# A change to a kernel

A Trainium2 kernel in Tile. Each change is traced through the code before it is run; then its result is given, and at the end why.

## The inputs

From the reference program:

~~~python
kernel_name = 'mk_gnn_ffn_d1_gnn_r16_0cce89'
~~~

The reference program's inputs, by name, type and shape:

~~~text
x: float32 [3125, 256]
src: int32 [103125]
dst: int32 [103125]
edge_weight1: float32 [103125, 1]
L0_gnn_mW1: float32 [513, 256]
L0_gnn_mb1: float32 [256]
L0_gnn_ln_g: float32 [256]
L0_gnn_ln_b: float32 [256]
L0_gnn_mW2: float32 [256, 256]
L0_gnn_mb2: float32 [256]
L0_gnn_uW1: float32 [512, 256]
L0_gnn_ub1: float32 [256]
L0_gnn_uW2: float32 [256, 256]
L0_gnn_ub2: float32 [256]
L0_ffn_attention_mask: float32 [8, 1, 1, 256]
L0_ffn_wr: float32 [256, 1]
L0_ffn_br: float32 [1]
L0_ffn_w1: float32 [256, 1024]
L0_ffn_b1: float32 [1024]
L0_ffn_w2: float32 [1024, 256]
L0_ffn_b2: float32 [256]
~~~

## The kernel

This version passes the check below. Parts that the changes do not touch are left out, as marked.

~~~python
from contextlib import ExitStack
from itertools import chain
import concourse.bass as bass
import concourse.tile as tile
from concourse import mybir
from concourse._compat import with_exitstack
F32 = mybir.dt.float32
F16 = mybir.dt.float16
I16 = mybir.dt.int16
I32 = mybir.dt.int32
AF = mybir.ActivationFunctionType
ALU = mybir.AluOpType
PSUM = bass.MemoryType.PSUM
DRAM = bass.MemoryType.DRAM
# ... lines 15 to 28 stand in the diff
MAINR = NT * RPT
SPILLR = NS * JR
DUMP = MAINR + SPILLR
# ... lines 32 to 37 stand in the diff
    V = nc.vector
    c = 1 - 2.2e-4
    return [
        lambda: V.tensor_scalar(u.bitcast(I32), v.bitcast(I32), 0.5, float(0x1FBB4F2E - 2 * (1 << 23)),
                                op0=ALU.mult, op1=ALU.add),
        lambda: V.reciprocal(r, u),
        lambda: V.scalar_tensor_tensor(r, v, c / 16, r, op0=ALU.mult, op1=ALU.mult),
        lambda: V.scalar_tensor_tensor(u, u, c, r, op0=ALU.mult, op1=ALU.add),
        lambda: V.reciprocal(r, u),
        lambda: V.scalar_tensor_tensor(r, v, 4.0 / 16, r, op0=ALU.mult, op1=ALU.mult),
        lambda: V.tensor_add(u, u, r),
        lambda: V.reciprocal(r, u),
    ]
def rsqrt(nc, pool, v, P, n, nm):
# ... lines 52 to 58 left out
def constants(tc, g, cp):
    nc = tc.nc
    V = nc.vector
# ... lines 62 to 64 left out
    g.idf = cp.tile([128, 128], F32, name="idf")
    V.tensor_scalar(g.idf, ia, 0.0, None, op0=ALU.is_equal)
    g.idh = cp.tile([128, 128], F16, name="idh")
    V.tensor_copy(g.idh, g.idf)
    g.one = cp.tile([2, 128], F16, name="one")
# ... lines 70 to 73 left out
    pr = cp.tile([128, 2], F32, name="pr")
# ... lines 75 to 77 left out
    V.tensor_add(pr[:, 0:1], pr[:, 0:1], pr[:, 1:2])
    V.tensor_scalar(pr[:, 1:2], pr[:, 0:1], NBN + 0.5, -100.0, op0=ALU.is_gt, op1=ALU.mult)
    V.tensor_add(g.pid, pr[:, 0:1], pr[:, 1:2])
    g.ck = cp.tile([NB, 1], F32, name="ck")
    cb = cp.tile([NB, 1], F32, name="cb")
    iota(nc, g.ck, [[0, 1]], SOFF, -NBN)
    V.tensor_scalar(cb, g.ck, 0.0, None, op0=ALU.is_gt)
    V.tensor_add(g.ck, g.ck, cb)
def w2_prep(tc, g, cp, psum, mW2, mb2, ln_g, ln_b):
    nc = tc.nc
    V = nc.vector
    with tc.tile_pool(name="w2p", bufs=1) as p:
        w = p.tile([128, 2, 256], F32, name="w2w")
        nc.sync.dma_start(w, mW2.rearrange("(c p) n -> p c n", p=128))
# ... lines 92 to 110 stand in the diff
            V.tensor_sub(ws[:, c, :], ws[:, c, :], u)
# ... lines 112 to 118 stand in the diff
    V.tensor_sub(b, b, bh)
    V.tensor_scalar(b, b, g.idf[:2, 1:2], None, op0=ALU.mult)
    r = cp.tile([2, 256], F16, name=nm)
    V.tensor_scalar(r, bh, g.idf[:2, 0:1], None, op0=ALU.mult)
    V.tensor_add(r, r, b)
    return r
def node_prologue(tc, g, P, x, mW1, mb1, Bd, Ad, xhd, hTd):
    nc = tc.nc
    V = nc.vector
    c1, p, ps = P("npc", 1), P("np", 2), P("nps", 2, space=PSUM)
# ... lines 129 to 131 left out
    groups = [(0, 5), (5, 10), (10, 15), (15, 20), (20, 25)]
    nc.sync.dma_start(xa[:, 0:5], xv[:, 0:5])
    for a in range(2):
        nc.sync.dma_start(W[:, :, a], mW1[256 * a:256 * a + 256].rearrange("(c p) n -> p c n", p=128))
    for a, b in groups[1:]:
        nc.sync.dma_start(xa[:, a:b], xv[:, a:b])
    b1 = c1.tile([2, 256], F32, name="b1b")
    nc.sync.dma_start(b1, bass.AP(tensor=mb1.tensor, offset=mb1.offset, ap=[[0, 2], [1, 256]]))
    b1r = two_rows(nc.gpsimd, g, c1, c1, b1, "b1r")
    w = c1.tile([1, 256], F32, name="w1d")
    nc.sync.dma_start(w, mW1[512:513])
    wh = c1.tile([1, 2, 256], F16, name="w1h")
    nc.gpsimd.tensor_copy(wh[:, 0], w)
# ... lines 145 to 151 stand in the diff
    nb = c1.tile([125, 25], F32, name="nnb")
    r1 = c1.tile([125, 25], F32, name="nr1")
    r = c1.tile([125, 25], F32, name="nr")
    H, HT, AB = {}, {}, {}
    def stats(t):
        s6 = p.tile([125, 6], F32, name="s6")
        V.bn_stats(s6, xa[:, t])
        V.bn_aggr(st[:, t], s6)
        for a, b in groups:
            if b == t + 1:
                V.tensor_scalar(v[:, a:b], st[:, a:b, 1], EPS, None, op0=ALU.add)
                u = p.tile([125, 5], F32, name="nu")
                for f in rsqrt_steps(nc, v[:, a:b], u, r[:, a:b]):
# ... lines 165 to 173 left out
    for i in range(28):
        if 1 <= i <= 25:
            tp = ps.tile([128, 2, 125], F32, name="tp", bufs=1)
# ... lines 177 to 216 left out
    for e in range(2):
        nc.sync.dma_start(g.T[64 * e:64 * e + m, k], Ad[e, k * NBN:])
    yield
def mix(parts):
    end = max(n for _, n in parts)
    live = [[f, n / end, 0.0] for f, n in parts]
    while live:
        for x in live:
            x[2] += x[1]
            while x[2] >= 1 - 1e-6 and x[0] is not None:
                x[2] -= 1
                if next(x[0], mix) is mix:
                    x[0] = None
                else:
# ... lines 231 to 237 stand in the diff
    def __init__(self, tc, g, P, src, dst, d2, table):
        self.tc, self.g, self.table = tc, g, table
        self.src = src.rearrange("(p c) -> p c", p=LN)
        self.dst = dst.rearrange("(p c) -> p c", p=LN)
        self.d2 = d2.rearrange("(p c) o -> p (c o)", p=LN)
        nc = tc.nc
        V = nc.vector
        self.c1 = c1 = P("so_c", 1)
        self.w = P("so_w", 1)
        self.mk = P("so_mk", 2)
        self.oh = P("so_oh", 2)
        self.rc = P("so_rc", 2)
        self.A, self.scat, self.n = {}, [], 0
# ... lines 251 to 263 left out
        V.tensor_scalar(self.SL, g.ia, 0.0, None, op0=ALU.is_gt)
# ... lines 265 to 268 left out
        self.on = c1.tile([NB1, NB1], F32, name="on")
# ... lines 270 to 273 left out
        pi = c1.tile([128, NB], I32, name="pi")
        nc.gpsimd.iota(pi, pattern=[[-1, NB]], base=0, channel_multiplier=1)
        self.pat = c1.tile([128, NB], F16, name="pat")
        pt2 = c1.tile([128, NB], F16, name="pt2")
        V.tensor_scalar(self.pat, pi, 0.0, 64.0, op0=ALU.is_equal, op1=ALU.mult)
        V.tensor_scalar(pt2, pi, 64.0, None, op0=ALU.is_equal)
# ... lines 280 to 286 stand in the diff
        R = len(ROUNDS)
        self.kb = c1.tile([NB1, NS], F32, name="kb")
        self.cap = c1.tile([NB1, 1], F32, name="cap")
        self.bst = c1.tile([NB1, R], F32, name="bst")
# ... lines 291 to 293 left out
        iota(nc, kd, [[JR, NS]], DUMP, 0)
        iota(nc, kp[:, 0:1], [[0, 1]], 0, 1)
        V.tensor_scalar(kp[:, 1:2], kp[:, 0:1], float(NB), None, op0=ALU.is_equal)
        V.tensor_scalar(kp[:, 2:3], kp[:, 0:1], float(NB - 1), None, op0=ALU.is_equal)
        V.tensor_sub(kd, kd, self.kb)
        V.scalar_tensor_tensor(self.kb, kd, kp[:, 1:2], self.kb, op0=ALU.mult, op1=ALU.add)
        V.tensor_scalar(self.cap, kp[:, 2:3], float((CAPL - CAP) * RPT), float(CAPR), op0=ALU.mult, op1=ALU.add)
# ... lines 301 to 308 left out
    def psum(self, i):
        return self.pl.tile([128, 512], F32, name="so%d" % i, bufs=self.nbuf[i])
    def prefix(self, x, n, nm):
        V = self.tc.nc.vector
# ... lines 313 to 320 left out
    def slots_len(self, rho):
        return 2 * ((NB + 1) // 2) + 17
    def slots(self, rho):
        g, nc = self.g, self.tc.nc
        V, w = nc.vector, self.w
        s0, s1 = ROUNDS[rho]
        NB1 = NB + 1
        ns = s1 - s0
        C = ns * SC
        ec = min(EC, s1 * SC) - s0 * SC
        cs = slice(s0 * SC, s0 * SC + ec)
        psum = self.psum
# ... lines 333 to 341 left out
        F = a["F"] = w.tile([LN, 4, C], F16, name="fld", bufs=2)
# ... lines 343 to 371 left out
        S = lambda nm: w.tile([NB1, ns], F32, name=nm)
        r = S("r")
        V.tensor_scalar(r, inc[:, :, SC - 1], 1.0 / RUN, (RUN - 1.0) / RUN - 0.375, op0=ALU.mult, op1=ALU.add)
        V.tensor_scalar(r, r, MAGIC, MAGIC, op0=ALU.add, op1=ALU.subtract)
# ... lines 376 to 384 left out
        ST = w.tile([128, C], F16, name="ST")
# ... lines 386 to 390 left out
        V.tensor_scalar(q, q, MAGIC, MAGIC, op0=ALU.add, op1=ALU.subtract)
# ... lines 392 to 394 left out
        V.tensor_tensor(self.car[:, 0:1], self.car[:, 0:1], self.bst[:, rho:rho + 1], op=ALU.max)
        pre = S("pre")
        inr = self.prefix(r, ns, "pr")
        V.tensor_sub(pre, inr, r)
        V.tensor_scalar(pre, pre, self.car[:, 0:1], None, op0=ALU.add)
        V.tensor_add(self.car[:, 0:1], self.car[:, 0:1], inr[:, ns - 1:ns])
        room = S("room")
        V.tensor_scalar(room, pre, self.cap, -1.0, op0=ALU.subtract, op1=ALU.mult)
        V.tensor_scalar(room, room, 0.0, None, op0=ALU.max)
        V.tensor_tensor(room, room, r, op=ALU.min)
        yield
        sr = S("sr")
        V.tensor_sub(sr, r, room)
        ins = self.prefix(sr, ns, "sq")
# ... lines 409 to 415 stand in the diff
        V.tensor_sub(l1, l1, ro)
        V.tensor_add(room, ro, room)
        V.tensor_copy(brk[64:64 + NB], room[:NB])
        V.tensor_sub(l2, ins, sr)
        yield
        V.tensor_scalar(l2, l2, sp[:, 1, 0:1], float(MAINR), op0=ALU.add, op1=ALU.add)
        V.tensor_scalar(l2, l2, self.car[:, 1:2], None, op0=ALU.add)
        V.tensor_sub(l2, l2, room)
# ... lines 424 to 436 stand in the diff
        V.scalar_tensor_tensor(DD[:, :, 1], dh, -128.0, dd, op0=ALU.mult, op1=ALU.add)
        yield
        m = w.tile([LN, C], F32, name="m")
        V.memset(m, float(RUN * JR))
        RQ = []
        for k in range(0, NB + 1, 2):
            ks = range(k, min(k + 2, NB))
            ms = [mk(i) for i in ks]
            for mm, R in RQ:
                V.copy_predicated(m, mm.bitcast(I16), R)
            Rt = psum(1).rearrange("p (h c) -> p h c", h=2)
# ... lines 448 to 454 stand in the diff
        V.tensor_tensor(F[:, 2, :ec], srci[:, :ec], t[:, :ec], op=ALU.add)
        V.tensor_scalar(F[:, 3, :ec], dsti[:, :ec], -float(DOFF), None, op0=ALU.add)
        nc.scalar.copy(F[:, 0, :ec], d2f[:, :ec])
        V.tensor_sub(F[:, 1, :ec], d2f[:, :ec], F[:, 0, :ec])
        yield
        mi, ti = srci, dsti
        lo = a["lo"] = w.tile([LN, C], F16, name="lo", bufs=2)
        co = a["co"] = w.tile([LN, C], F16, name="co", bufs=2)
        V.tensor_copy(mi, m)
        V.tensor_scalar(ti, mi, 2, 127, op0=ALU.logical_shift_right, op1=ALU.bitwise_and)
        V.tensor_copy(lo, ti)
        yield
# ... lines 467 to 472 stand in the diff
        self.tc.nc.vector.tensor_scalar(m, bn, float(k), None, op0=ALU.is_equal)
        return m
    def place_len(self, rho):
        s0, s1 = ROUNDS[rho]
        return 10 * (s1 - s0) + 11
    def place(self, rho):
        tc, nc = self.tc, self.tc.nc
        V = nc.vector
        s0, s1 = ROUNDS[rho]
        ns = s1 - s0
        a = self.A[rho]
        F, lo, co = a["F"], a["lo"], a["co"]
        def half(c0):
            sl = slice(c0, c0 + HC)
            LO = self.oh.tile([LN, 128, HC], F16, name="LO")
            CO = self.oh.tile([LN, 32, HC], F16, name="CO")
            VV = self.oh.tile([LN, 4, 32, HC], F16, name="VV")
            for h in range(2):
                hs = slice(64 * h, 64 * h + 64)
                V.tensor_tensor(LO[:, hs], self.iL[:LN, hs], lo[:, None, sl].to_broadcast([LN, 64, HC]), op=ALU.is_equal)
                if h == 0:
                    yield
            V.tensor_tensor(CO, self.iL[:LN, :32], co[:, None, sl].to_broadcast([LN, 32, HC]), op=ALU.is_equal)
            yield
            for i in range(0, 4, 2):
                V.tensor_tensor(VV[:, i:i + 2], CO[:, None].to_broadcast([LN, 2, 32, HC]),
                                F[:, i:i + 2, None, sl].to_broadcast([LN, 2, 32, HC]), op=ALU.mult)
                if i == 0:
                    yield
            return LO, VV
        def mm(pp, LO, VV, h):
            ps = pp[:, :128].rearrange("p (f c) -> p f c", f=4)
# ... lines 505 to 511 stand in the diff
            for h in range(8):
                nc.tensor.matmul(pd[:, h], cm[:, h * 128:(h + 1) * 128], a["DD"][:, s, :], start=True, stop=True)
            rec = self.rc.tile([128, 32, 4], F16, name="rec", bufs=3)
            nc.scalar.copy(rec, pp[:, :128].rearrange("p (f c) -> p c f", f=4))
            yield
            dx = self.rc.tile([128, 8], F32, name="dx")
            di = self.rc.tile([128, 8], I32, name="di", bufs=3)
# ... lines 519 to 521 left out
        def build():
            pend = None
            for s in range(ns):
# ... lines 525 to 544 left out
        for _ in build():
            yield
        while self.scat:
            yield
    def scatter(self, apart=False):
        if self.scat:
            nc, tc = self.tc.nc, self.tc
            di, rec, h = self.scat.pop(0)
            if not apart:
                nc.gpsimd.memset(self.gap, 0.0)
            i = nc.gpsimd.indirect_dma_start(
                out=self.table, out_offset=bass.IndirectOffsetOnAxis(ap=di[:, h:h + 1], axis=0),
                in_=rec[:, RUN * h:RUN * h + RUN].rearrange("p i w -> p (i w)"), in_offset=None)
            if self.n:
                tc.declare_no_dep(i.ins, group="scatter", reason="distinct rows")
            self.n += 1
            tc.add_to_no_dep_group("scatter", i.ins)
# ... lines 562 to 573 stand in the diff
    a, al = BAND[b] * RPT, (NB - 1) * CAPR + BANDL[b] * RPT
    nc.sync.dma_start(bl[:NB - 1].rearrange("k s f -> k (s f)"),
                      so.table[:(NB - 1) * CAPR].rearrange("(k r) w -> k (r w)", k=NB - 1)[:, a * w:(a + n * RPT) * w])
    nc.sync.dma_start(bl[NB - 1:NB].rearrange("k s f -> k (s f)"),
# ... lines 578 to 590 stand in the diff
        V.tensor_scalar(pln[:, 0, s], bl[:, s, 2], g.ck, None, op0=ALU.add)
        nc.scalar.copy(pln[:, 1:3, s], bl[:, s, 0:2].rearrange("k s f -> k f s"))
        tpt = so.psum(0).bitcast(F16)
        tp = tpt[:, :128].rearrange("p (f k) -> p f k", f=2)[:, :, :NB]
# ... lines 595 to 624 stand in the diff
                self.groups.append((b, a, e - a, a - t0, len(self.pairs)))
                for j in range(a, e, 2):
                    assert j + 1 < e
                    self.pairs.append((y, j - a, j))
# ... lines 629 to 634 stand in the diff
        d = self.G[y] = {}
        x = d["x"] = self.po.tile([128, 1024], F16, name="x")
        pl = self.B[b][0][0:1, o * 128:(o + n) * 128]
        nc.sync.dma_start(x[:, :n * 128], bass.AP(tensor=pl.tensor, offset=pl.offset, ap=[[0, 128], [1, n * 128]]))
    def onehot_t(self, y):
        nc, g = self.nc, self.g
        b, a, n, o, _ = self.groups[y]
        d = self.G[y]
        ot = d["ot"] = self.po.tile([128, 1024], F16, name="ot", bufs=3)
        nc.vector.tensor_scalar(ot[:, :n * 128], d.pop("x")[:, :n * 128], g.pid, None, op0=ALU.is_equal)
        pl = self.B[b][0][1:3, o * 128:(o + n) * 128]
        nc.sync.dma_start(ot[62:64, :n * 128], pl)
        nc.sync.dma_start(ot[126:128, :n * 128], pl)
    def onehot(self, q):
        y, j0, _ = self.pairs[q]
        b, a, n, o, _ = self.groups[y]
        k = min(4, n - j0)
        of = self.po.tile([128, 4, 64], F32, name="of", bufs=3)
# ... lines 653 to 656 left out
    def half(self, q):
        y, j0, _ = self.pairs[q]
        return j0 % 4 == 0, j0 % 4 == 2 or j0 + 2 == self.groups[y][2]
    def pre(self, q):
        y, j0, a = self.pairs[q]
# ... lines 662 to 666 left out
        self.Q[q] = dict(pre=pre)
    def gather(self, q):
        nc, e = self.nc, self.Q[q]
        y, j0, _ = self.pairs[q]
        b, a, n, o, _ = self.groups[y]
        s = e["s"] = self.p.tile([128, 2, 256], F32, name="s", bufs=15)
        nc.scalar.copy(s, e.pop("pre"))
        for j in range(2):
            c = o + j0 + j
            nc.gpsimd.indirect_dma_start(out=s[:, j], out_offset=None, in_=self.Bd,
                                         in_offset=bass.IndirectOffsetOnAxis(ap=self.B[b][2][:, c:c + 1], axis=0),
                                         compute_op=ALU.add)
            self.so.scatter(True)
            if len(self.so.scat) > 8:
                self.so.scatter()
    def silu1(self, q):
# ... lines 683 to 739 stand in the diff
            for c in range(2):
                nc.tensor.matmul(y[:, j], zt[:, 1, c], g.Wh[:, c], start=False, stop=(c == 1))
# ... lines 742 to 785 stand in the diff
        def beside(final=False):
            nonlocal quota
            if final:
                self.so.scatter()
            for i in range(len(side)):
                gen, rate, credit = side[i]
                credit += rate
                while credit >= 1 or final:
                    if final:
                        self.so.scatter()
                    credit -= 1
                    if next(gen, self) is self:
                        credit, gen = -1e9, None
                        break
                side[i] = (gen, rate, credit)
            side[:] = [x for x in side if x[0] is not None]
        for q in range(-LX, self.NP + 6):
            if q in starts:
                if side: print("burst", q, side)
# ... lines 805 to 810 stand in the diff
            if y is not None:
                self.X(y)
            done = do(self.aggr, q - 2) or []
            do(self.mm2, q)
            do(self.pre, q + L0)
# ... lines 816 to 833 stand in the diff
            for st, k in outq:
                if st == 1:
                    self.out2(*k)
                    nxtq.append((2, k))
            outq = nxtq + [(0, k) for k in done]
            y = self.starts.get(q + LX - 3)
            if y is not None:
# ... lines 841 to 848 stand in the diff
        assert not outq and not self.rsq and not side
def spill(tc, g, nrows, table, Td, Bd, aT, mW1):
    nc = tc.nc
    V = nc.vector
    with tc.tile_pool(name="sp0", bufs=1) as p0:
        nf = p0.tile([1, 1], F32, name="nf")
        ni = p0.tile([1, 1], I32, name="ni")
        V.tensor_scalar(nf, nrows, RUN / 128.0, 0.5 - RUN / 256.0, op0=ALU.mult, op1=ALU.add)
        V.tensor_scalar(nf, nf, MAGIC, MAGIC, op0=ALU.add, op1=ALU.subtract)
        V.tensor_copy(ni, nf)
        n = nc.values_load(ni, min_val=0, max_val=SPILLR * RUN // 128)
        with tc.If(n > 0), ExitStack() as ex:
            P = lambda nm, b, **kw: ex.enter_context(tc.tile_pool(name=nm, bufs=b, **kw))
# ... lines 862 to 870 left out
            with tc.For_i(0, n, 1) as i:
                R = p.tile([128, 4], F16, name="R")
# ... lines 873 to 890 left out
                gb = p.tile([128, 256], F32, name="gb")
# ... lines 892 to 900 left out
                st = p.tile([128, 6], F32, name="st")
                mv = p.tile([128, 2], F32, name="mv")
                v = p.tile([128, 1], F32, name="v")
                V.bn_stats(st, s)
                V.bn_aggr(mv, st)
                V.tensor_scalar(v, mv[:, 1:2], EPS, None, op0=ALU.add)
# ... lines 907 to 909 left out
                zt = ps.tile([128, 2, 128], F32, name="zt")
                for c in range(2):
                    nc.tensor.transpose(zt[:, c], z[:, c * 128:(c + 1) * 128], g.idf)
                zh = p.tile([128, 2, 128], F16, name="zh")
                zl = p.tile([128, 2, 128], F16, name="zl")
# ... lines 915 to 921 stand in the diff
                m = p.tile([128, 256], F32, name="m")
                nc.scalar.activation(m, y, AF.Silu)
                oh = p.tile([128, N], F32, name="oh")
                V.tensor_scalar(oh, io, f[:, 5:6], None, op0=ALU.is_equal)
                for c in range(2):
                    for o in range(0, N, 500):
                        k = min(500, N - o)
                        pa = ps.tile([128, 500], F32, name="pa", bufs=2)
                        nc.tensor.matmul(pa[:, :k], m[:, c * 128:(c + 1) * 128], oh[:, o:o + k], start=True, stop=True)
                        V.tensor_add(aT[:, c, o:o + k], aT[:, c, o:o + k], pa[:, :k])
def split16(nc, pool, src, shape, nm):
# ... lines 933 to 937 left out
def node_epilogue(tc, g, aT, exh, hTd, xhd, out, uW1, ub1, uW2, ub2, wr, br, w1, b1, w2, b2):
    nc = tc.nc
    V = nc.vector
    blocks = [(b * 4, 4) for b in range(6)] + [(24, 1)]
    with ExitStack() as ex:
        P = lambda n, b, **kw: ex.enter_context(tc.tile_pool(name=n, bufs=b, **kw))
        c1 = P("ep_c", 1)
# ... lines 945 to 954 left out
        nc.sync.dma_start(wrb, bass.AP(tensor=wr.tensor, offset=wr.offset, ap=[[0, 125], [1, 256]]))
        brb = c1.tile([125, 1], F32, name="brb")
        nc.sync.dma_start(brb, bass.AP(tensor=br.tensor, offset=br.offset, ap=[[0, 125], [1, 1]]))
        fb1 = c1.tile([128, 8], F32, name="fb1")
        nc.sync.dma_start(fb1, b1.rearrange("(c p) -> p c", p=128))
        with tc.tile_pool(name="ep_w", bufs=1) as pw:
# ... lines 961 to 972 left out
        one = c1.tile([1, 128], F16, name="one")
        V.memset(one, 1.0)
        before = c1.tile([125, 125], F32, name="before")
        V.tensor_scalar(before, g.ia[:125, :125], 0.0, None, op0=ALU.is_lt)
        pst, pp = P("ep_st", 2), P("ep_ps", 1, space=PSUM)
        p = exh.enter_context(tc.tile_pool(name="ep_p", bufs=2, side="right"))
        for bt, nt in blocks:
# ... lines 980 to 991 left out
            st = pst.tile([125, 4, 2], F32, name="st")
# ... lines 993 to 1004 left out
            for j in range(nt):
# ... lines 1006 to 1011 left out
                tp = pp.tile([128, 2, 125], F32, name="tp", bufs=2)
# ... lines 1013 to 1017 left out
        V.tensor_scalar(wt, wt, brb, None, op0=ALU.add)
        wrow = c1.tile([125, 25, 125], F32, name="wrow")
        for t0 in range(0, 25, 4):
            n = min(4, 25 - t0)
            tp = pp.tile([125, 4, 125], F32, name="tp", bufs=2)
# ... lines 1023 to 1042 left out
        for bt, nt in blocks:
            n0, n = bt * 125, nt * 125
            hh = p.tile([128, 8, 500], F16, name="hh")
            hl = p.tile([128, 8, 500], F16, name="hl")
# ... lines 1047 to 1074 left out
def gnn_ffn_kernel(ctx, tc, x, src, dst, edge_weight1, mW1, mb1, ln_g, ln_b, mW2, mb2, uW1, ub1, uW2, ub2,
                   wr, br, w1, b1, w2, b2, out):
    nc = tc.nc
    g = Kit()
    pools = lambda ex, **d: lambda n, b, **kw: ex.enter_context(tc.tile_pool(name=n, bufs=b, **{**d, **kw}))
    cp = pools(ctx)("cp", 1)
    dr = pools(ctx)("dr", 1, space=DRAM)
    table = dr.tile([NROWS, 4 * RUN], F16, name="table")
    Bd = dr.tile([N, 256], F32, name="Bd")
    xhd = dr.tile([N, 256], F32, name="xhd")
    Ad = dr.tile([2, N, 256], F16, name="Ad")
    hTd = dr.tile([128, 2, N], F32, name="hTd")
# ... lines 1087 to 1134 stand in the diff
        "L0_gnn_mb2", "L0_gnn_uW1", "L0_gnn_ub1", "L0_gnn_uW2", "L0_gnn_ub2", "L0_ffn_wr", "L0_ffn_br", "L0_ffn_w1",
        "L0_ffn_b1", "L0_ffn_w2", "L0_ffn_b2"]
_OUTS = [((N, D), "float32")]
def kernel(**inputs):
# ... lines 1139 to 1145 left out
    for name in _INS:
        a = _np.ascontiguousarray(inputs[name])
        arrays[f"in_{name}_dram"] = a
        args.append(nc.dram_tensor(f"in_{name}_dram", a.shape, _mybir.dt.from_np(a.dtype), kind="ExternalInput").ap())
    for i, (shape, dtype) in enumerate(_OUTS):
        dt = _mybir.dt.from_np(_np.dtype(dtype))
        args.append(nc.dram_tensor(f"out_{i}_dram", shape, dt, kind="ExternalOutput").ap())
# ... lines 1153 to 1156 left out
~~~

## The check

Each version is built for the chip and then run in the instruction-level simulator with its race detector on. The run must end, and the outputs must be finite and agree with the reference within bounds. A version can fail by a data race, a semaphore race, a deadlock, NaN or inf, wrong values, a read of memory that it has not written, or a refusal by the build. The simulator fills memory that was never written with NaN and refuses most reads of bytes that still belong to an earlier tile. Tile gives a tile its slot at its first write; tiles of one tag take their slots in the order in which the code first writes them, while other ready work may be reordered; a deadlock over slots is found when the kernel is built. The race detector takes semaphore waits and drains, with what follows from them, as order. Queue order serves between TensorE's matmuls and transposes, except in the row-tile case below; on another engine it does not order a compute instruction's write after an earlier compute instruction's read, whatever the distance. It also counts as data races, when nothing orders them, two engines on one PSUM bank and 32-partition quadrant, reads included; two matmuls from different row tiles of one tiling mode into one bank and quadrant; and two Pool instructions in which different Q7 cores both read or both write the same 16 partitions, the cores being counted from each operand's start partition. A wait on an engine's compute instruction covers its earlier compute instructions. Most reads of SBUF or PSUM bytes last written under another tensor's name are refused, padding included.

## Change 1, to the kernel above

~~~diff
--- before.py
+++ after.py
@@ -15,14 +15,16 @@
 N, D, E = 3125, 256, 103125
 EPS = 1e-5
 KK = 1561
-NBN, NB = 62, 51
-CAP, CAPL = 17, 8
+NBN, NB = 61, 52
+HB = NB // 2
+CAP, CAPL = 17, 7
 NT = CAP * (NB - 1) + CAPL
+SR = 64 + NB
 LN, EC = 125, 825
 SC, NS, HC = 30, 28, 15
 ROUNDS = [(0, 4), (4, 12), (12, 20), (20, 28)]
 BAND = [0, 2, 7, 12, CAP]
-BANDL = [0, 0, 2, 4, CAPL]
+BANDL = [0, 2, 3, 4, CAPL]
 RUN, JR = 4, 1024
 RPT = 128 // RUN
 CAPR = CAP * RPT
@@ -32,6 +34,7 @@
 NROWS = DUMP + NS * JR
 MAGIC = 12582912.0
 SOFF, DOFF = 25 * NBN, 1562
+SCALE = 4.0
 class Kit:
     pass
 def rsqrt_steps(nc, v, u, r):
@@ -92,19 +95,19 @@
         gb = p.tile([128, 2, 2], F32, name="w2g")
         nc.scalar.dma_start(gb[:, :, 0], ln_g.rearrange("(c p) -> p c", p=128))
         nc.scalar.dma_start(gb[:, :, 1], ln_b.rearrange("(c p) -> p c", p=128))
-        b2 = p.tile([2, 256], F32, name="w2b")
-        nc.scalar.dma_start(b2, bass.AP(tensor=mb2.tensor, offset=mb2.offset, ap=[[0, 2], [1, 256]]))
+        b2 = p.tile([128, 256], F32, name="w2b")
+        nc.scalar.dma_start(b2, bass.AP(tensor=mb2.tensor, offset=mb2.offset, ap=[[0, 128], [1, 256]]))
         on = p.tile([128, 128], F32, name="w2on")
         V.memset(on, 1.0 / 256)
         ws = p.tile([128, 2, 256], F32, name="w2s")
         for c in range(2):
             V.tensor_scalar(ws[:, c, :], w[:, c, :], gb[:, c, 0:1], None, op0=ALU.mult)
         u = psum(1).rearrange("p (h n) -> p h n", h=2)
-        bc, u = u[:2, 1], u[:, 0]
+        bc, u = u[:, 1], u[:, 0]
         for c in range(2):
             nc.tensor.matmul(u, on, ws[:, c, :], start=(c == 0), stop=(c == 1))
         for c in range(2):
-            nc.tensor.matmul(bc, gb[:, c, 1:2].to_broadcast([128, 2]), w[:, c, :], start=(c == 0), stop=(c == 1))
+            nc.tensor.matmul(bc, gb[:, c, 1:2].to_broadcast([128, 128]), w[:, c, :], start=(c == 0), stop=(c == 1))
         g.Wh = cp.tile([128, 2, 256], F16, name="Wh")
         g.Wl = cp.tile([128, 2, 256], F16, name="Wl")
         for c in range(2):
@@ -112,7 +115,17 @@
         V.tensor_copy(g.Wh, ws)
         V.tensor_sub(g.Wl, ws, g.Wh)
         V.tensor_add(b2, bc, b2)
-        g.bc = two_rows(nc.vector, g, p, cp, b2, "bc")
+        pm = p.tile([128, 2], F32, name="w2m")
+        V.tensor_add(pm[:, 0:1], g.idf[:, 1:2], g.idf[:, 33:34])
+        V.tensor_add(pm[:, 1:2], g.idf[:, 65:66], g.idf[:, 97:98])
+        V.tensor_add(pm[:, 0:1], pm[:, 0:1], pm[:, 1:2])
+        V.tensor_scalar(pm[:, 1:2], pm[:, 0:1], -1.0, 1.0, op0=ALU.mult, op1=ALU.add)
+        bh = p.tile([128, 256], F16, name="w2bh")
+        V.tensor_copy(bh, b2)
+        V.tensor_sub(b2, b2, bh)
+        V.tensor_scalar(b2, b2, pm[:, 0:1], None, op0=ALU.mult)
+        g.bc = cp.tile([128, 256], F16, name="bc")
+        V.scalar_tensor_tensor(g.bc, bh, pm[:, 1:2], b2, op0=ALU.mult, op1=ALU.add)
 def two_rows(V, g, p, cp, b, nm):
     bh = p.tile([2, 256], F16, name=nm + "h")
     V.tensor_copy(bh, b)
@@ -145,7 +158,7 @@
     nc.gpsimd.tensor_sub(wh[:, 1], w, wh[:, 0])
     nc.gpsimd.memset(g.T[:, NB - 1], 0.0)
     for i in range(2):
-        for o in (62, 63):
+        for o in range(NBN, 64):
             nc.sync.dma_start(g.T[64 * i + o:64 * i + o + 1], wh[:, i:i + 1, :].to_broadcast([1, NB, 256]))
     st = c1.tile([125, 25, 2], F32, name="nst")
     v = c1.tile([125, 25], F32, name="nv")
@@ -231,7 +244,7 @@
                     yield
         live = [x for x in live if x[0] is not None]
 def until(so, rho):
-    while "co" not in so.A.get(rho, ()):
+    while "ok" not in so.A.get(rho, ()):
         yield
     yield
 class Sort:
@@ -280,7 +293,7 @@
         V.tensor_add(self.pat, self.pat, pt2)
         self.iL = c1.tile([128, 128, HC], F16, name="iL")
         iota(nc, self.iL, [[1, 128], [0, HC]], 0, 0)
-        self.iJ = c1.tile([116, JR], F16, name="iJ")
+        self.iJ = c1.tile([SR, JR], F16, name="iJ")
         iota(nc, self.iJ, [[1, JR]], 0, 0)
         self.jj = c1.tile([128, 8], F32, name="jj")
         iota(nc, self.jj, [[128, 8]], 0, 1)
@@ -409,7 +422,7 @@
         nc.tensor.matmul(sp[:, 1, 0:1], self.U, ins[:, ns - 1:ns], start=True, stop=True)
         nc.tensor.matmul(sp[:, 2, 0:1], self.on, ins[:, ns - 1:ns], start=True, stop=True)
         l1, l2 = S("l1"), S("l2_")
-        brk = a["brk"] = w.tile([116, ns], F32, name="brk", bufs=2)
+        brk = a["brk"] = w.tile([SR, ns], F32, name="brk", bufs=2)
         V.memset(brk, 1.0e6)
         V.tensor_copy(brk[:NB1], ro)
         V.tensor_add(l1, self.kb[:, s0:s1], pre)
@@ -424,13 +437,13 @@
         V.tensor_add(self.car[:, 1:2], self.car[:, 1:2], sp[:, 2, 0:1])
         nc.tensor.matmul(sp[:, 3], g.idf[:NB1, :NB1], l1, start=True, stop=False)
         nc.tensor.matmul(sp[:, 3], self.nsh, l2, start=False, stop=True)
-        dd = w.tile([116, ns], F32, name="dd")
+        dd = w.tile([SR, ns], F32, name="dd")
         V.memset(dd, 0.0)
         yield
         V.tensor_copy(dd[:NB1], sp[:, 3])
         V.tensor_sub(dd[64:64 + NB], l2[:NB], l1[:NB])
-        DD = a["DD"] = w.tile([116, ns, 2], F16, name="DD", bufs=2)
-        dh = w.tile([116, ns], F32, name="dh")
+        DD = a["DD"] = w.tile([SR, ns, 2], F16, name="DD", bufs=2)
+        dh = w.tile([SR, ns], F32, name="dh")
         V.tensor_scalar(dh, dd, 1.0 / 128, MAGIC, op0=ALU.mult, op1=ALU.add)
         V.tensor_scalar(dh, dh, MAGIC, None, op0=ALU.subtract)
         V.tensor_copy(DD[:, :, 0], dh)
@@ -448,7 +461,7 @@
             RQ = [(mm, Rt[:LN, i % 2, :C]) for i, mm in zip(ks, ms)]
             for i, (mm, R) in zip(ks, RQ):
                 nc.tensor.matmul(R, self.SL[:LN, :LN], mm, start=True, stop=False)
-                nc.tensor.matmul(R, self.pat[:115, i:i + 1].to_broadcast([115, LN]), ST[:115], start=False, stop=True)
+                nc.tensor.matmul(R, self.pat[:SR, i:i + 1].to_broadcast([SR, LN]), ST[:SR], start=False, stop=True)
             yield
         for mm, R in RQ:
             V.copy_predicated(m, mm.bitcast(I16), R)
@@ -467,6 +480,7 @@
         V.tensor_scalar(ti, mi, 9, 2, op0=ALU.logical_shift_right, op1=ALU.logical_shift_left)
         V.tensor_scalar(mi, mi, 3, None, op0=ALU.bitwise_and)
         V.tensor_add(co, ti, mi)
+        a["ok"] = True
         yield
     def mask(self, bn, k, C):
         m = self.mk.tile([LN, C], F16, name="mk", bufs=4)
@@ -505,7 +519,7 @@
             for c in range(HC):
                 nc.tensor.matmul(ps, LO[:, :, c], VV[:, :, :, c], start=(h == 0 and c == 0), stop=(h == 1 and c == HC - 1))
         def finish(s, pp):
-            cm = self.rc.tile([116, JR], F16, name="cm")
+            cm = self.rc.tile([SR, JR], F16, name="cm")
             V.tensor_scalar(cm, self.iJ, a["brk"][:, s:s + 1], None, op0=ALU.is_ge)
             yield
             pd = pp[:, 128:144].rearrange("p (h w) -> p h w", h=8)
@@ -562,12 +576,18 @@
 def band_tiles(b, k):
     T = BAND if k < NB - 1 else BANDL
     return T[b + 1] - T[b]
+def band_order(b):
+    n = band_tiles(b, 0)
+    r = [(k, t) for p in range(HB - 1) for t in range(n) for k in (p, p + HB)]
+    return r + [(k, t) for k in (HB - 1, NB - 1) for t in range(band_tiles(b, k))]
 def load_len(b):
     return 2 + band_tiles(b, 0)
-def load(tc, g, so, pb, dr, b, B):
+def load(tc, g, so, pb, pr, dr, b, B):
     nc = tc.nc
     V = nc.vector
-    n = band_tiles(b, 0)
+    n, nl = band_tiles(b, 0), band_tiles(b, NB - 1)
+    nt = n * (NB - 1) + nl
+    H = HB - 1
     w = RUN * 4
     nm = max(band_tiles(i, 0) for i in range(len(ROUNDS)))
     bl = pb.tile([NB, nm * 128, 4], F16, name="bl")[:, :n * 128]
@@ -578,13 +598,20 @@
                       so.table[al:al + n * RPT].rearrange("(k r) w -> k (r w)", k=1))
     yield
     pln = pb.tile([NB, 3, nm * 128], F16, name="pl")[:, :, :n * 128]
-    Rs = pb.tile([128, NB, n], F16, name="Rs%d" % b)
-    Rd = pb.tile([128, NB, n], I32, name="Rd%d" % b)
-    planes = dr.tile([3, NB * n * 128], F16, name="planes%d" % b)
+    Rs = pr.tile([128, nt], F16, name="Rs%d" % b)
+    Rd = pr.tile([128, nt], I32, name="Rd%d" % b)
+    planes = dr.tile([3, nt * 128], F16, name="planes%d" % b)
+    pv = planes[:, :2 * H * n * 128].rearrange("f (p t a s) -> a f p t s", p=H, t=n, a=2)
     for t in range(n + 1):
         if t:
-            V.tensor_copy(Rs[:, :, t - 1], tp[:, 0])
-            V.tensor_scalar(Rd[:, :, t - 1], tp[:, 1], float(DOFF), None, op0=ALU.add)
+            V.tensor_copy(Rs[:, :2 * H * n].rearrange("q (p t a) -> q t a p", p=H, t=n)[:, t - 1],
+                          tp[:, 0].rearrange("q (a p) -> q a p", a=2)[:, :, :H])
+            V.tensor_scalar(Rd[:, :2 * H * n].rearrange("q (p t a) -> q t a p", p=H, t=n)[:, t - 1],
+                            tp[:, 1].rearrange("q (a p) -> q a p", a=2)[:, :, :H], float(DOFF), None, op0=ALU.add)
+            for k, o, m in ((H, 2 * H * n, n), (NB - 1, (2 * H + 1) * n, nl)):
+                if t - 1 < m:
+                    V.tensor_copy(Rs[:, o + t - 1:o + t], tp[:, 0, k:k + 1])
+                    V.tensor_scalar(Rd[:, o + t - 1:o + t], tp[:, 1, k:k + 1], float(DOFF), None, op0=ALU.add)
         if t == n:
             break
         s = slice(t * 128, t * 128 + 128)
@@ -595,30 +622,39 @@
         nc.tensor.transpose(tp[:, 1], bl[:, s, 3], g.idh[:NB, :NB])
         nc.tensor.transpose(tp[:, 0], pln[:, 0, s], g.idh[:NB, :NB])
         if t == n - 1:
-            nc.sync.dma_start(planes.rearrange("f (k s) -> k f s", k=NB), pln)
-        yield
-    B[b] = (planes, Rs.rearrange("p k t -> p (k t)"), Rd.rearrange("p k t -> p (k t)"))
+            for f in range(3):
+                for i in range(2):
+                    nc.sync.dma_start(pv[i, f], pln[i * HB:i * HB + H, f].rearrange("p (t s) -> p t s", t=n))
+            o = 2 * H * n * 128
+            nc.sync.dma_start(planes[:, o:o + n * 128].rearrange("f (k s) -> k f s", k=1), pln[H:HB])
+            if nl:
+                nc.sync.dma_start(planes[:, o + n * 128:].rearrange("f (k s) -> k f s", k=1), pln[NB - 1:NB, :, :nl * 128])
+        yield
+    B[b] = (planes, Rs, Rd)
     yield
 class Pipe:
     L0, L1, LZ = 18, 13, 6
     LX = 23
-    def __init__(self, tc, g, so, P, Bd, aT, B):
-        self.tc, self.nc, self.g, self.so, self.Bd, self.aT, self.B = tc, tc.nc, g, so, Bd, aT, B
+    RG = 8
+    def __init__(self, tc, g, so, P, Bd, B):
+        self.tc, self.nc, self.g, self.so, self.Bd, self.B = tc, tc.nc, g, so, Bd, B
         self.po = P("ml_o", 2)
         self.p = P("ml_p", 2)
         self.pst = P("ml_st", 3)
+        c = P("ml_c", 1)
         self.pp = P("ps_pre", 1, space=PSUM)
         self.py = P("ps_y", 2, space=PSUM)
         self.pa = P("ps_a", 2, space=PSUM)
-        self.bank = P("ps_t", 1, space=PSUM).tile([128, 2, 256], F32, name="bank")
-        self.G, self.Q, self.rsq, self.AG = {}, {}, [], {}
+        self.ag = c.tile([128, HB, 256], F32, name="agg")
+        self.sb = [c.tile([128, 2 * self.RG, 32], F16, name="sb%d" % i) for i in range(2)]
+        for t in self.sb:
+            self.nc.gpsimd.memset(t, 0.0)
+        self.G, self.Q, self.S, self.rsq, self.AG = {}, {}, {}, [], {}
         self.T, self.pairs, self.groups, self.first = [], [], [], []
         for b in range(len(ROUNDS)):
             t0 = len(self.T)
             self.first.append((len(self.pairs), len(self.groups)))
-            for k in range(NB):
-                n = band_tiles(b, k)
-                self.T += [(b, k, t, n) for t in range(n)]
+            self.T += [(b, k, t, band_tiles(b, k)) for k, t in band_order(b)]
             for a in range(t0, len(self.T), 8):
                 e = min(a + 8, len(self.T))
                 y = len(self.groups)
@@ -629,6 +665,8 @@
         assert len(self.T) == NT
         self.NP = len(self.pairs)
         self.starts = {x[4]: y for y, x in enumerate(self.groups)}
+    def band(self, q):
+        return self.groups[self.pairs[q][0]][0]
     def X(self, y):
         nc = self.nc
         b, a, n, o, _ = self.groups[y]
@@ -683,57 +721,65 @@
         s = self.Q[q]["s"]
         self.nc.scalar.activation(s, s, AF.Silu)
     def stats(self, q):
-        y, j0, _ = self.pairs[q]
-        if j0 == 0:
-            self.G[y]["st"] = self.pst.tile([128, 4, 2, 3], F32, name="st")
-        self.nc.vector.bn_stats(self.G[y]["st"][:, j0 // 2].rearrange("p a b -> p (a b)"),
+        z, i = q // self.RG, q % self.RG
+        if i == 0:
+            self.S[z] = dict(st=self.pst.tile([128, self.RG, 2, 3], F32, name="st"))
+        self.nc.vector.bn_stats(self.S[z]["st"][:, i].rearrange("p a b -> p (a b)"),
                                 self.Q[q]["s"].rearrange("p t f -> p f t"))
-        if j0 + 2 == self.groups[y][2]:
-            self.rsq += self.rs_ops(y)
-    def rs_ops(self, y):
-        V, d, n = self.nc.vector, self.G[y], self.groups[y][2]
+        if i == self.RG - 1 or q == self.NP - 1:
+            self.rsq += self.rs_ops(z, 2 * i + 2)
+    def rs_ops(self, z, n):
+        V, nc, d = self.nc.vector, self.nc, self.S[z]
         m2 = d["st"].rearrange("p a b c -> p (a b) c")[:, :n, 2]
-        v, u, r = (self.pst.tile([128, 8], F32, name=c)[:, :n] for c in ("v", "u", "r"))
+        v, u, r = (self.pst.tile([128, 2 * self.RG], F32, name=c) for c in ("v", "u", "r"))
+        if n < 2 * self.RG:
+            V.memset(v, 1.0)
         d["r"] = r
-        return [lambda: V.tensor_scalar(v, m2, 1.0 / 256, EPS, op0=ALU.mult, op1=ALU.add)] + rsqrt_steps(self.nc, v, u, r) + \
-            [lambda: d.update(ready=True)]
+        m = self.RG // 4
+        sb, w = self.sb[z % 2], u.rearrange("p (a c j) -> p a j c", a=m, j=2)
+        sv = sb.rearrange("p (a j c) t -> p a j c t", a=m, j=2)
+        def turn():
+            d["sT"] = self.pst.tile([128, self.RG // 2, 128], F16, name="sT", bufs=2)
+            nc.sync.dma_start_transpose(d["sT"], sb.rearrange("p t f -> p (t f)"))
+        return [lambda: V.tensor_scalar(v[:, :n], m2, SCALE * SCALE / 256, SCALE * SCALE * EPS, op0=ALU.mult, op1=ALU.add)] + \
+            rsqrt_steps(nc, v, u, r) + \
+            [lambda: V.tensor_copy(sv[:, :, :, :, 0], w), lambda: V.tensor_copy(sv[:, :, :, :, 1], w),
+             lambda: V.tensor_sub(sv[:, :, :, :, 2], w, sv[:, :, :, :, 0]), turn]
     def pop(self, n):
         for _ in range(min(n, len(self.rsq))):
             self.rsq.pop(0)()
-    def high(self, q, eng, j):
+    def high(self, q, eng):
         e = self.Q[q]
-        y, j0, _ = self.pairs[q]
-        assert self.G[y]["ready"]
-        if "hl" not in e:
-            if self.half(q)[0]:
-                self.hl = self.p.tile([128, 4, 2, 256], F16, name="hl")
-            e["hlt"] = self.hl
-            e["hl"] = self.hl[:, j0 % 4:j0 % 4 + 2]
-        r = self.G[y]["r"][:, j0 + j:j0 + j + 1]
+        j = self.pairs[q][1] % 4
+        if self.half(q)[0]:
+            self.hl = self.p.tile([128, 4, 2, 256], F16, name="hl")
+        e["hlt"] = self.hl
+        h = self.hl[:, j:j + 2, 0]
         if eng == "a":
-            self.nc.scalar.activation(e["hl"][:, j, 0], e["s"][:, j], AF.Copy, scale=r)
+            self.nc.scalar.activation(h, e["s"], AF.Copy, scale=SCALE)
         else:
-            self.nc.vector.tensor_scalar(e["hl"][:, j, 0], e["s"][:, j], r, None, op0=ALU.mult)
+            self.nc.vector.tensor_scalar(h, e["s"], SCALE, None, op0=ALU.mult)
     def low(self, q):
         e = self.Q[q]
-        y, j0, _ = self.pairs[q]
-        for j in range(2):
-            self.nc.vector.scalar_tensor_tensor(e["hl"][:, j, 1], e["s"][:, j], self.G[y]["r"][:, j0 + j:j0 + j + 1],
-                                                e["hl"][:, j, 0], op0=ALU.mult, op1=ALU.subtract)
+        j = self.pairs[q][1] % 4
+        h = e["hlt"][:, j:j + 2]
+        self.nc.vector.scalar_tensor_tensor(h[:, :, 1], e.pop("s"), SCALE, h[:, :, 0], op0=ALU.mult, op1=ALU.subtract)
         if self.half(q)[1]:
-            j0 = j0 % 4
-            n = j0 + 2
+            n = j + 2
             zt = self.p.tile([128, 4, 2, 2, 128], F16, name="zt", bufs=3)
             self.nc.sync.dma_start_transpose(zt[:, :n].rearrange("p t h c e -> p (t h c) e"),
                                              e["hlt"][:, :n].rearrange("p t h f -> p (t h f)"))
             for i in range(0, n, 2):
-                self.Q[q - (j0 - i) // 2]["zt"] = zt[:, i:i + 2]
+                self.Q[q - (j - i) // 2]["zt"] = zt[:, i:i + 2]
     def mm2(self, q):
         nc, e, g = self.nc, self.Q[q], self.g
         y = e["y"] = self.py.tile([128, 2, 256], F32, name="y")
         for j in range(2):
+            i = q % self.RG
+            o = 32 * (i % 4)
+            sT = self.S[q // self.RG]["sT"][:, i // 4 * 2 + j]
             zt = e["zt"][:, j]
-            nc.tensor.matmul(y[:, j], g.one, g.bc, start=True, stop=False)
+            nc.tensor.matmul(y[:, j], sT[o:o + 3], g.bc[o:o + 3], start=True, stop=False, tile_position=(o, 0))
             for c in range(2):
                 nc.tensor.matmul(y[:, j], zt[:, 0, c], g.Wh[:, c], start=False, stop=False)
                 nc.tensor.matmul(y[:, j], zt[:, 0, c], g.Wl[:, c], start=False, stop=False)
@@ -742,44 +788,51 @@
     def silu2(self, q):
         e = self.Q[q]
         e["m"] = self.p.tile([128, 2, 256], F32, name="m")
-        self.nc.scalar.activation(e["m"], e["y"], AF.Silu)
+        for j in range(2):
+            i = 2 * (q % self.RG) + j
+            self.nc.scalar.activation(e["m"][:, j], e["y"][:, j], AF.Silu, scale=self.S[q // self.RG]["r"][:, i:i + 1])
     def aggr(self, q):
         nc, e = self.nc, self.Q.pop(q)
         y, j0, a = self.pairs[q]
         done = []
         for j in range(2):
             b, k, t, n = self.T[a + j]
-            if t == 0:
-                self.AG[k] = self.pa.tile([128, 256], F32, name="ag")
-            o = (t % 2) * 64
-            nc.tensor.matmul(self.AG[k][o:o + 64], e["of"][:, j, :], e["m"][:, j], start=(t < 2), stop=(t >= n - 2))
+            p, o = k % HB, 64 * (k // HB)
+            if p not in self.AG:
+                self.AG[p] = self.pa.tile([128, 256], F32, name="ag"), []
+            ag, seen = self.AG[p]
+            nc.tensor.matmul(ag[o:o + 64], e["of"][:, j, :], e["m"][:, j], start=(t == 0), stop=(t == n - 1))
             if t == n - 1:
-                done.append((b, k))
+                seen.append(k)
+                if len(seen) == sum(band_tiles(b, i) > 0 for i in (p, p + HB)):
+                    done.append((b, p))
         return done
-    def out1(self, b, k):
-        ags = self.AG[k, "s"] = self.p.tile([128, 256], F32, name="ags")
-        self.nc.scalar.copy(ags, self.AG.pop(k))
-    def out2(self, b, k):
-        ags = self.AG.pop((k, "s"))
-        tp = self.AG[k, "t"] = self.bank[:, 0].rearrange("p (c n) -> p c n", c=2)
+    def out1(self, b, p):
+        V = self.nc.vector
+        ag, seen = self.AG.pop(p)
+        m = 64 * len(seen)
+        o = self.ag[:m, p]
+        if b == 0:
+            V.tensor_copy(o, ag[:m])
+        else:
+            V.tensor_add(o, o, ag[:m])
+        return b == len(ROUNDS) - 1
+    def out2(self, b, p):
         for c in range(2):
-            self.nc.tensor.transpose(tp[:, c], ags[:, c * 128:(c + 1) * 128], self.g.idf)
-    def out3(self, b, k):
-        V, tp = self.nc.vector, self.AG.pop((k, "t"))
-        n = min(NBN, N - k * NBN)
-        o = self.aT[:, :, k * NBN:k * NBN + n]
-        if (BAND if k < NB - 1 else BANDL)[b] == 0:
-            V.tensor_copy(o, tp[:, :, 0:n])
-        else:
-            V.tensor_add(o, o, tp[:, :, 0:n])
-        V.tensor_add(o, o, tp[:, :, 64:64 + n])
-    def run(self, streams):
+            self.nc.tensor.transpose(self.bank[:, c, :128], self.ag[:, p, c * 128:(c + 1) * 128], self.g.idf)
+    def out3(self, b, p):
+        for i in range(2):
+            a = (p + i * HB) * NBN
+            n = min(NBN, N - a)
+            self.nc.scalar.copy(self.aT[:, :, a:a + n], self.bank[:, :, 64 * i:64 * i + n])
+    def run(self, streams, sorted_):
         ok = lambda q: 0 <= q < self.NP
         outq = []
         def do(f, q, *a):
             if ok(q):
                 return f(q, *a)
         L0, L1, LZ, LX = self.L0, self.L1, self.LZ, self.LX
+        last = len(ROUNDS) - 1
         starts = {self.first[b][0] - LX: b for b in range(len(ROUNDS))}
         side, quota = [], 0.0
         end = 0
@@ -805,6 +858,8 @@
                 while side:
                     beside(True)
                 b = starts[q]
+                if b == last:
+                    sorted_()
                 nxt = self.first[b + 1][0] - LX if b + 1 < len(ROUNDS) else self.NP
                 side = [(gen, pieces / (frac * (nxt - q) - 2), 0.0) for gen, pieces, frac in streams[b]]
             y = self.starts.get(q + LX)
@@ -816,18 +871,15 @@
             nxtq = []
             do(self.gather, q + L0 - 1)
             do(self.silu2, q - 1)
-            if ok(q + LZ):
-                self.high(q + LZ, "a", 0)
-                if self.groups[self.pairs[q + LZ][0]][0] < len(ROUNDS) - 1:
-                    self.high(q + LZ, "a", 1)
+            if ok(q + LZ) and self.band(q + LZ) < last:
+                self.high(q + LZ, "a")
             do(self.silu1, q + L1)
-            for st, k in outq:
-                if st == 0:
-                    self.out1(*k)
-                    nxtq.append((1, k))
             self.pop(1)
             do(self.low, q + LZ - 1)
             self.pop(2)
+            for st, k in outq:
+                if st == 0 and self.out1(*k):
+                    nxtq.append((1, k))
             for st, k in outq:
                 if st == 2:
                     self.out3(*k)
@@ -841,8 +893,8 @@
                 self.onehot_t(y)
             if ok(q + 1) and self.half(q + 1)[0]:
                 self.onehot(q + 1)
-            if ok(q + LZ) and self.groups[self.pairs[q + LZ][0]][0] == len(ROUNDS) - 1:
-                self.high(q + LZ, "v", 1)
+            if ok(q + LZ) and self.band(q + LZ) == last:
+                self.high(q + LZ, "v")
             self.pop(2)
             beside()
             do(self.stats, q + L1 - 1)
@@ -915,7 +967,7 @@
                 V.tensor_copy(zh, zt)
                 V.tensor_sub(zl, zt, zh)
                 y = ps.tile([128, 256], F32, name="y")
-                nc.tensor.matmul(y, g.one, g.bc, start=True, stop=False)
+                nc.tensor.matmul(y, g.one, g.bc[:2], start=True, stop=False)
                 for j, (a, b) in enumerate(((zh, g.Wh), (zh, g.Wl), (zl, g.Wh))):
                     for c in range(2):
                         nc.tensor.matmul(y, a[:, c], b[:, c], start=False, stop=(j + c == 3))
@@ -1087,48 +1139,51 @@
     Td = dr.tile([128, NB, 256], F16, name="Td")
     constants(tc, g, cp)
     nsp = cp.tile([1, 1], F32, name="nsp")
-    exr = ExitStack()
-    g.T = pools(exr, side="right")("ptt", 1).tile([128, NB, 256], F16, name="T")
-    aT = cp.tile([128, 2, N], F32, name="aT")
+    g.T = pools(ctx, side="right")("ptt", 1).tile([128, NB, 256], F16, name="T")
     R = len(ROUNDS)
-    with ExitStack() as exs:
-        P = pools(exs)
-        so = Sort(tc, g, P, src, dst, edge_weight1, table)
-        pb = P("ml_b", 1)
-        B = {}
-        with ExitStack() as ex:
-            P = pools(ex)
-            so.pl, so.nbuf = P("so_ps0", 1, space=PSUM), (1, 3)
-            pro = node_prologue(tc, g, P, x, mW1, mb1, Bd, Ad, xhd, hTd)
-            with tc.manual_schedule():
-                next(pro)
-                for _ in mix([(chain(so.slots(0), so.place(0)), so.slots_len(0) + so.place_len(0)), (pro, 29)]):
-                    so.scatter()
-                w2_prep(tc, g, cp, so.psum, mW2, mb2, ln_g, ln_b)
-                s1 = so.slots(1)
-                for _ in range(so.slots_len(1) // 2 - load_len(0)):
-                    next(s1)
-                for _ in load(tc, g, so, pb, dr, 0, B):
-                    next(s1)
-        with ExitStack() as ex:
-            P = pools(ex)
-            so.pl, so.nbuf = P("so_ps", 1, space=PSUM), (1, 1)
-            pipe = Pipe(tc, g, so, P, Bd, aT, B)
-            streams = []
-            for b in range(R):
-                st = []
-                left = so.slots_len(1) - so.slots_len(1) // 2 if b == 0 else 0
-                if b + 2 < R:
-                    st.append((chain(s1, so.slots(b + 2)), left + so.slots_len(b + 2), 0.95))
-                if b + 1 < R:
-                    st.append((chain(until(so, b + 1), so.place(b + 1), range(4), load(tc, g, so, pb, dr, b + 1, B)),
-                               so.place_len(b + 1) + 4 + load_len(b + 1) + left * 3 // 2, 0.95))
-                streams.append(st)
-            with tc.manual_schedule():
-                pipe.run(streams)
+    exs = ExitStack()
+    so = Sort(tc, g, pools(exs, side="right"), src, dst, edge_weight1, table)
+    pb = pools(exs, side="right")("ml_b", 1)
+    exm = ExitStack()
+    P = pools(exm)
+    pr = P("ml_r", 1)
+    B = {}
+    with ExitStack() as ex:
+        P = pools(ex)
+        so.pl, so.nbuf = P("so_ps0", 1, space=PSUM), (1, 3)
+        pro = node_prologue(tc, g, P, x, mW1, mb1, Bd, Ad, xhd, hTd)
+        with tc.manual_schedule():
+            next(pro)
+            for _ in mix([(chain(so.slots(0), so.place(0)), so.slots_len(0) + so.place_len(0)), (pro, 29)]):
+                so.scatter()
+            w2_prep(tc, g, cp, so.psum, mW2, mb2, ln_g, ln_b)
+            s1 = so.slots(1)
+            for _ in range(so.slots_len(1) // 2 - load_len(0)):
+                next(s1)
+            for _ in load(tc, g, so, pb, pr, dr, 0, B):
+                next(s1)
+    pipe = Pipe(tc, g, so, pools(exm), Bd, B)
+    so.pl, so.nbuf = pools(exs)("so_ps", 1, space=PSUM), (1, 2)
+    streams = []
+    for b in range(R):
+        st = []
+        left = so.slots_len(1) - so.slots_len(1) // 2 if b == 0 else 0
+        if b + 2 < R:
+            st.append((chain(s1, so.slots(b + 2)), left + so.slots_len(b + 2), 0.95))
+        if b + 1 < R:
+            st.append((chain(until(so, b + 1), so.place(b + 1), range(4), load(tc, g, so, pb, pr, dr, b + 1, B)),
+                       so.place_len(b + 1) + 4 + load_len(b + 1) + left * 3 // 2, 0.95))
+        streams.append(st)
+    def sorted_():
         nc.vector.tensor_copy(nsp, so.car[0:1, 1:2])
+        exs.close()
+        pipe.aT = pools(ctx, side="right")("ml_t", 1).tile([128, 2, N], F32, name="aT")
+        pipe.bank = pools(exm)("ps_t", 1, space=PSUM).tile([128, 2, 256], F32, name="bank")
+    with tc.manual_schedule():
+        pipe.run(streams, sorted_)
+    aT = pipe.aT
+    exm.close()
     spill(tc, g, nsp, table, Td, Bd, aT, mW1)
-    exr.close()
     with ExitStack() as exh:
         node_epilogue(tc, g, aT, exh, hTd, xhd, out, uW1, ub1, uW2, ub2, wr, br, w1, b1, w2, b2)
 _INS = ["x", "src", "dst", "edge_weight1", "L0_gnn_mW1", "L0_gnn_mb1", "L0_gnn_ln_g", "L0_gnn_ln_b", "L0_gnn_mW2",
~~~

### Trace

1. Hunks in order.
- Constants: `NBN, NB = 61, 52`, `HB = 26`, `CAPL = 7`, `SR = 116`, `BANDL = [0,2,3,4,7]`, `SCALE = 4`.
- `w2_prep`: `b2`, `bc` grow to 128 partitions; mask `pm`; `g.bc` is [128,256].
- Prologue: `g.T` rows `range(NBN, 64)`.
- `until` waits on `"ok"`; 116 and 115 become `SR` (`iJ`, `brk`, `dd`, `DD`, `dh`, `cm`, `pat`, `ST`).
- `band_order`, `load`: tile order (p, t, half); `Rs`, `Rd` in pool `ml_r`; `planes` by several DMAs.
- `Pipe`: `agg`, `sb0/1`, `sT`; stats over 8 pairs; `high`/`low` scale by 4; bias matmul on `sT[o:o+3]` with `tile_position=(o, 0)`; `silu2` takes `scale=r`; `ag` holds blocks p and p+26; `out1..3` rewritten.
- `run`: `sorted_()`, `out1` moved. `spill`: `g.bc[:2]`. Top level: pool lifetimes, `nbuf (1, 2)`, late `aT` and `bank`.

2. Counts. NT = 17·51+7 = 874, NP = 437. Bands have n = 2, 5, 5, 5 and nl = 2, 1, 1, 3, so nt = 104, 256, 256, 258: sum 874, all even, both asserts hold. Pairs start at 0, 52, 180, 308. The last block holds 3125 − 51·61 = 14 nodes. `a["ok"]` adds no yield, so `slots_len` follows NB alone.

3. `ST[:SR]`. Before, NB = 51 and 115 = 64+51; now 116 = 64+52, the same relation. The 116 of `iJ` exceeded the old 64+NB by one and now equals it; `brk` and `dd` are memset whole, and `brk[64:64+NB]` ends at 116. The writes of `ST` are left out.

4. `g.bc`. `pm[:,0]` is 1 on partitions 1, 33, 65, 97, where `g.bc` gets `b2 − bh`; elsewhere `bh`. Rows o, o+1, o+2 are hi, lo, hi, and `g.bc[:2]` is hi, lo, as `spill` needs. `u` and `bc` share a bank, but the `u` group ends before `bc` starts, and `start` clears bits, not data. `V.tensor_add(b2, bc, b2)` has one PSUM input.

5. `g.pid` and `g.ck`. SOFF = 1525; `ck` = 1525 − 61k plus 1 for k < 25. The table gains row 61 of each half, written with the same `wh` as 62 and 63. Can `pid` select it? `is_gt NBN + 0.5` removes values above 61.5; the first term of `pr` is left out, so row 61 cannot be mapped here. The row is written, so it is finite: `memset(g.T[:, NB-1])` and rows 61..63 cover what the `Ad` loads leave.

6. `load`. Column of (p, t, a) is p·2n + 2t + a in both `Rs` and `pv`, equal to `band_order`. For b = 1: columns 0..249, then block 25 at 250..254, block 51 at 255; all 256 are written. `pln[26:51]` goes to a = 1, `pln[25:26]` and `pln[51:52]` to the tail. The DMA destinations are disjoint.

7. Arithmetic of the scale. v = 16(var+eps). `rsqrt_steps`: with u ≈ √v/4, first step gives ≈ √v/2, second gives √v/2 + (v/4)/(√v/2) = √v. So u = 4σ, r = 1/(4σ). y = 4·s·W + u·bias, and `silu2` scales by r: s·W/σ + bias. The mean drops out because `ws` is centred by `tensor_sub(ws, ws, u)`. Columns 0, 1, 2 of `sb` are uh, uh, ul against hi, lo, hi. The sum is right.

8. `sb` to `sT` layout. m = 2. u index = 8a + 2c + j, which equals 2i + j for i = 4a + c. `sb` slot = 8a + 4j + c; flat column = slot·32 + t, so transpose block = 2a + j and row = 32c + t. `mm2` reads block `i//4*2 + j`, rows `32*(i%4)`..+3: a match. Columns 3..31 hold the `memset` zero under the same name. Last group z = 54: pairs 432..436, n = 10; `memset(v, 1.0)` fills the rest.

9. Trace order of `sT`. `stats(8z+7)` is traced at the end of q = 8z−5. The list has 1+8+3+1 = 13 operations at 5 pops per trip: q = 8z−4, −3, −2; `turn` falls at 8z−2, before `mm2(8z)`. For z = 54: stats at q = 424, turn at 427, use from 432. Slots: `sT(z+2)` is written at 8z+14, after `mm2(8z+7)`; `r(z+3)` long after `silu2` at 8z+8. All transposing DMAs issue from `nc.sync`, one stream.

10. Row tiles in `mm2`. The bias matmul has K = 3 at row 0, 32, 64 or 96. The Trainium skill (PSUM — Partial Sum Buffer) states that different row tiles may not write one bank at once. Within one pair o is constant for j = 0, 1. `y` is 2 KiB, one bank, two slots: pair q and q+2 share a bank with o differing by 64. Does anything order them? The slot is reused only after `silu2(q)` read `y`; that activation waited on the matmuls of q, and the first write of q+2 waits on it. The order follows from semaphores. The eight-wide K = 128 matmuls are another tiling mode, so queue order serves. `start=True` for j = 1 clears bits after j = 0 finished.

11. `aggr`. Blocks p and p+26 write partitions 0..63 and 64..127: separate quadrants, so each `start=(t == 0)` clears only its own bits. Both blocks have tiles in every band, `len(seen)` = 2, m = 128. Slots: in band 0, p takes two pairs; aggr at trips A, A+1, `out1(p)` at A+2, `ag(p+2)` first written at A+4. Key p = 25 is popped one trip after done and next used a band later. Band 0 copies into `agg[:, p]` for all 26 p before any add.

12. `sorted_` at q = 308−23 = 285. The side streams are drained first; `load(3)` follows `place(3)`, whose `while self.scat` leaves the list empty, so later `so.scatter` calls emit nothing. `nsp` is copied before `exs.close()`. `Rs`, `Rd` live in `exm`, `planes` in DRAM. `out2`/`out3` run only for b = 3, after `bank` and `aT` exist. `out3` covers 0..3124: 51·61 plus 14.

13. PSUM. Before: `ps_pre` + 2 + 2 + 1 + `so` 2. Now `ps_pre` + 4 + `so` 3, the same total; afterwards `bank` replaces 3. `so_ps` is opened last and closed first. Right side: `ptt`, sort pools, `ml_b`; these close before `ml_t` opens.

14. `bank` reuse. Per trip: `out3(p−1)` is traced before `out2(p)`; ScalarE reads and TensorE writes one tile, ordered by Tile's dependencies. Done events in band 3 are five trips apart; the last (pair 436) is aggregated at q = 438, out1 439, out2 440, out3 441, inside `NP + 6` = 443.

15. SBUF. During the sort, `agg` (26·1024 = 26,624 B) replaces `aT` (25,000 B); `sb` adds 2 KiB, `sT` 2 KiB, `ags` drops 2 KiB, `g.T` gains 512 B. `aT` takes the freed sort space, of which `so_oh` alone is 2·(3840+960+3840) = 17,280 B besides `iL`, `iJ`, `bl`, `pl`. In the epilogue `g.T` (26 KiB) now stays open, since `exr.close()` is gone. The epilogue tiles are mostly left out, so the total cannot be formed; `ep_p` opens on the right above `ml_t` and closes first.

16. Weighing. No printed line gives a fault. Open risks, in order of meeting: space in the epilogue with `g.T` kept, then constants in left-out lines for NBN = 61. The riskiest new access is the row-tiled bias matmul into `y`, closed by the read `activation(e["m"][:, j], e["y"][:, j], ...)` that gates the slot. The version is expected to pass.

Verdict before the run: it passes the check (chance of passing: 62 in 100).

### Result

The version passed the check.

## Why change 1 passed

A near version failed with a data race:

~~~text
PsumBankConflict: PSUM bank conflict (core 0): PE WRITE(y_2992) and the earlier PE WRITE(y_2992) both use PSUM bank 1, partitions 0-31, and nothing orders them: the earlier instruction is PE instruction #1350 and engine PE is only synchronized with PE instructions through #1314. PSUM collision: two Tensor Engine matmuls from different row tiles (stationary operands at SBUF partitions 0 and 32, tiling mode 32x128) write the same PSUM bank quadrant (partitions 0-127 and 0-127) without ordering. The PE array runs different row tiles of one tiling mode concurrently; on trn2 this is NRT error 1004 (PSUM_COLLISION) at 4 or more fp32 columns per matmul and silently wrong sums at 1-2 columns.
[cut]
~~~

From that version to this one:

~~~diff
--- before.py
+++ after.py
@@ -732,15 +732,18 @@
         V, nc, d = self.nc.vector, self.nc, self.S[z]
         m2 = d["st"].rearrange("p a b c -> p (a b) c")[:, :n, 2]
-        v, u, r = (self.pst.tile([128, 2 * self.RG], F32, name=c)[:, :n] for c in ("v", "u", "r"))
+        v, u, r = (self.pst.tile([128, 2 * self.RG], F32, name=c) for c in ("v", "u", "r"))
+        if n < 2 * self.RG:
+            V.memset(v, 1.0)
         d["r"] = r
-        sb = self.sb[z % 2][:, :n]
-        k = -(-n // 4)
+        m = self.RG // 4
+        sb, w = self.sb[z % 2], u.rearrange("p (a c j) -> p a j c", a=m, j=2)
+        sv = sb.rearrange("p (a j c) t -> p a j c t", a=m, j=2)
         def turn():
             d["sT"] = self.pst.tile([128, self.RG // 2, 128], F16, name="sT", bufs=2)
-            nc.sync.dma_start_transpose(d["sT"][:, :k], self.sb[z % 2].rearrange("p t f -> p (t f)")[:, :k * 128])
-        return [lambda: V.tensor_scalar(v, m2, SCALE * SCALE / 256, SCALE * SCALE * EPS, op0=ALU.mult, op1=ALU.add)] + \
+            nc.sync.dma_start_transpose(d["sT"], sb.rearrange("p t f -> p (t f)"))
+        return [lambda: V.tensor_scalar(v[:, :n], m2, SCALE * SCALE / 256, SCALE * SCALE * EPS, op0=ALU.mult, op1=ALU.add)] + \
             rsqrt_steps(nc, v, u, r) + \
-            [lambda: V.tensor_copy(sb[:, :, 0:2], u[:, :, None].to_broadcast([128, n, 2])),
-             lambda: V.tensor_sub(sb[:, :, 2], u, sb[:, :, 0]), turn]
+            [lambda: V.tensor_copy(sv[:, :, :, :, 0], w), lambda: V.tensor_copy(sv[:, :, :, :, 1], w),
+             lambda: V.tensor_sub(sv[:, :, :, :, 2], w, sv[:, :, :, :, 0]), turn]
     def pop(self, n):
         for _ in range(min(n, len(self.rsq))):
@@ -773,7 +776,7 @@
         y = e["y"] = self.py.tile([128, 2, 256], F32, name="y")
         for j in range(2):
-            i = 2 * (q % self.RG) + j
+            i = q % self.RG
             o = 32 * (i % 4)
-            sT = self.S[q // self.RG]["sT"][:, i // 4]
+            sT = self.S[q // self.RG]["sT"][:, i // 4 * 2 + j]
             zt = e["zt"][:, j]
             nc.tensor.matmul(y[:, j], sT[o:o + 3], g.bc[o:o + 3], start=True, stop=False, tile_position=(o, 0))
~~~

The riskiest place is the K = 3 bias matmul in `mm2`, with `tile_position=(o, 0)`. `y` is [128, 2, 256] fp32, one 2 KiB bank, so j = 0 and j = 1 share it. The Trainium skill (PSUM — Partial Sum Buffer) states that different row tiles may not access one bank at once; the message agrees, including error 1004 at 4 or more columns.

The near version had `i = 2 * (q % self.RG) + j`, so `o = 32 * (i % 4)` gave 0 and 32 for even q. The message names one tile, `y_2992`, and stationary operands at partitions 0 and 32: the two bias matmuls of one even pair, since one `mm2` call writes each such tile and the `y` of `spill` takes `g.one` at row 0 only. The six K = 128 matmuls between them did not count as order.

Here `i = q % self.RG` keeps o equal for both j, so queue order serves. The operands move to separate blocks, `sT[:, i // 4 * 2 + j]`, and `sv` with `"p (a j c) t -> p a j c t"` puts each u at block 2a + j, row 32c. Pairs q and q+2 share a slot with rows 64 apart; the `silu2` read of `y` orders them. Before the change, `g.one` always sat at row 0. On a chip: not run.

The trace in hindsight. The forecast was right. Step 10 decided it: "Within one pair o is constant for j = 0, 1", supported by the layout count of step 8. Step 16 named the `silu2` read as the closing line; the near run points to `i = q % self.RG`.

False: step 10, "eight-wide K = 128 matmuls": six per j, each 256 columns wide. Step 14, "five trips apart": p = 25 has 5+3 = 8 tiles, so the last gap is four. Step 13, "these close before `ml_t` opens": the sort pools and `ml_b` close, but `ptt` is opened in `ctx` and stays open, as step 15 says.

Steps 3, 5 and 15 rested on left-out lines (`ST`, `pr`, the `Ad` loads, epilogue tiles). The pass settles epilogue space with `g.T` kept, and the NBN = 61 constants for these inputs.

To carry over. When a change adds small-K matmuls with a varying `tile_position` row, list the row for every matmul that writes the same PSUM bank. Within one live tile, matmuls of one tiling mode that write the same bank and quadrant must have equal rows, or a wait or an explicit drain must stand between them.
